# A change to a kernel

A Trainium2 kernel in Tile for eight cores. Each change is traced through the code before it is run; then its result is given, and at the end why.

## The inputs

From the reference program:

~~~python
kernel_name = 'mk_vit_tower_d1_tok_img768_r4_28b017'
~~~

The reference program's inputs, by name, type and shape, before any split over the cores:

~~~text
x: bfloat16 [64, 3, 224, 224]
L0_tok_W: bfloat16 [192, 768]
L0_tok_b: bfloat16 [192]
L0_tok_class_token: bfloat16 [1, 192]
L0_tok_pos_embed: bfloat16 [197, 192]
L0_attn_w_q: bfloat16 [8, 192, 96]
L0_attn_w_k: bfloat16 [8, 192, 96]
L0_attn_w_v: bfloat16 [8, 192, 96]
L0_attn_w_o: bfloat16 [8, 96, 192]
L0_attn_rel_emb: bfloat16 [8, 199, 96, 1]
L0_ffn_qkv_w: bfloat16 [192, 2304]
L0_ffn_qkv_b: bfloat16 [2304]
L0_ffn_q_norm_w: bfloat16 [64]
L0_ffn_q_norm_b: bfloat16 [64]
L0_ffn_k_norm_w: bfloat16 [64]
L0_ffn_k_norm_b: bfloat16 [64]
L0_ffn_wg_w: bfloat16 [192, 10]
L0_ffn_wg0_w: bfloat16 [192, 2]
L0_ffn_wg1_w: bfloat16 [192, 2]
L0_ffn_proj_w: bfloat16 [768, 192]
L0_ffn_proj_b: bfloat16 [192]
~~~

## The kernel

This version passes the check below.

~~~python
import concourse.bass as bass
import concourse.tile as tile
from concourse import mybir
from concourse.masks import make_identity
BF = mybir.dt.bfloat16
F32 = mybir.dt.float32
ACT = mybir.ActivationFunctionType
ALU = mybir.AluOpType
AX = mybir.AxisListType.X
NIMG = 8
NPAIR = 4
NXS = 3
NV1 = 4
NV2 = 3
NRS = 2
SEQ = 197
T = 99
T0 = (0, 98)
KROWS = (98, 99)
D = 192
H1, D1 = 8, 96
H2, D2 = 12, 64
PW = 2 * SEQ
XW = SEQ * 16
PERIOD = 21.0
LN_EPS = 1e-5
GATE_EPS = 1.1920928955078125e-07
def input_shard_spec():
    return {"x": (("core_a", "core_b", "hbm"), None, None, None)}
def kernel(tc, ins, outs):
    nc = tc.nc
    out = outs[0]
    PSUM = bass.MemoryType.PSUM
    with tc.tile_pool(name="const", bufs=1) as cp, \
         tc.tile_pool(name="work", bufs=2) as wp, \
         tc.tile_pool(name="ps", bufs=2, space=PSUM) as psp, \
         tc.tile_pool(name="pm", bufs=4, space=PSUM) as pmp:
        K = Kern(tc, nc, ins, out, cp, wp, psp, pmp)
        K.setup()
        K.run()
class Kern:
    def __init__(self, tc, nc, ins, out, cp, wp, psp, pmp):
        self.tc, self.nc, self.ins, self.out = tc, nc, ins, out
        self.cp, self.wp, self.psp, self.pmp = cp, wp, psp, pmp
        self.la = 0.0
        self.lv = 0.0
        self.lg = 0.0
        self.rings = {"s": (2, []), "m": (4, [])}
    def S(self):
        self.rings["s"][1].append(0.0)
        return self.psp.tile([128, 2, 512], F32, name="ps_s", tag="s")
    def M(self, dt=F32):
        self.rings["m"][1].append(0.0)
        if dt is F32:
            return self.pmp.tile([128, 512], F32, name="ps_m", tag="m")
        return self.pmp.tile([128, 1024], BF, name="ps_mb", tag="m")
    def act(self, out, in_, func, n, **kw):
        self.la += 70 + 0.833 * n
        return self.nc.scalar.activation(out, in_, func, **kw)
    def evac(self, out, in_, n, rate=1.04):
        if self.la + 0.833 * n <= self.lv + rate * n:
            self.act(out, in_, ACT.Copy, n)
        else:
            self.lv += 70 + rate * n
            self.nc.vector.tensor_copy(out, in_)
    def setup(self):
        nc, ins, cp = self.nc, self.ins, self.cp
        nc.scalar.preload_act_table_set("natural_log_exp_and_others")
        wn0 = self.wp.tile([128, 768], BF, name="wn0", tag="P2", bufs=3)
        wn1 = self.wp.tile([64, 768], BF, name="wn1", tag="P2", bufs=3)
        nc.sync.dma_start(out=wn0[:], in_=ins["L0_tok_W"][0:128, :])
        nc.scalar.dma_start(out=wn1[:], in_=ins["L0_tok_W"][128:192, :])
        self.X = []
        for n in range(NXS):
            self.X.append(cp.tile([96, XW], BF, name=f"x{n}"))
        self.load_x(0)
        self.ident = cp.tile([128, 128], BF, name="ident")
        make_identity(nc, self.ident[:])
        for n in range(NXS):
            nc.gpsimd.memset(self.X[n][:, 0:8], 0.0)
        pos = cp.tile([T, 2, D], BF, name="pos")
        brow = cp.tile([T, 2, D], BF, name="brow")
        for t in range(2):
            nc.scalar.dma_start(out=pos[:, t, :], in_=ins["L0_tok_pos_embed"][T0[t]:T0[t] + T, :])
            nc.scalar.dma_start(out=brow[:, t, :], in_=ins["L0_tok_b"][None, :].to_broadcast([T, D]))
        nc.scalar.dma_start(out=brow[0:1, 0, :], in_=ins["L0_tok_class_token"][:, :])
        self.tab = cp.tile([T, 2, D], F32, name="tab")
        nc.vector.tensor_add(self.tab[:], pos[:], brow[:])
        self.load_x(1)
        self.rel = self.wp.tile([100, 2, H1, D1], BF, name="rel", tag="P1", bufs=3)
        nc.scalar.dma_start(out=self.rel[:, 0], in_=ins["L0_attn_rel_emb"][:, 0:100, :, 0].rearrange("h j d -> j h d"))
        nc.scalar.dma_start(out=self.rel[0:99, 1], in_=ins["L0_attn_rel_emb"][:, 100:199, :, 0].rearrange("h j d -> j h d"))
        self.w1 = {}
        for k in "qkv":
            a = cp.tile([96, H1, D1], BF, name=f"w{k}0")
            b = cp.tile([96, H1, D1], BF, name=f"w{k}1")
            src = ins[f"L0_attn_w_{k}"]
            nc.sync.dma_start(out=a[:], in_=src[:, 0:96, :].rearrange("h e d -> e h d"))
            nc.sync.dma_start(out=b[:], in_=src[:, 96:192, :].rearrange("h e d -> e h d"))
            self.w1[k] = (a, b)
        self.wo = cp.tile([128, 6, D], BF, name="wo")
        nc.sync.dma_start(out=self.wo[:], in_=ins["L0_attn_w_o"][:, :, :].rearrange("h d e -> (h d) e").rearrange("(c p) e -> p c e", p=128))
        self.load_x(2)
        W2a = cp.tile([96, 2304], BF, name="w2a")
        W2b = cp.tile([97, 2304], BF, name="w2b")
        nc.sync.dma_start(out=W2a[:], in_=ins["L0_ffn_qkv_w"][0:96, :])
        nc.sync.dma_start(out=W2b[0:96, :], in_=ins["L0_ffn_qkv_w"][96:192, :])
        nc.sync.dma_start(out=W2b[96:97, :], in_=ins["L0_ffn_qkv_b"][None, :])
        ga = cp.tile([96, 14], BF, name="ga")
        gb = cp.tile([97, 14], BF, name="gb")
        nc.gpsimd.memset(gb[:], 0.0)
        for nm, c0, c1 in (("wg1", 0, 2), ("wg0", 2, 4), ("wg", 4, 14)):
            nc.sync.dma_start(out=ga[:, c0:c1], in_=ins[f"L0_ffn_{nm}_w"][0:96, :])
            nc.sync.dma_start(out=gb[0:96, c0:c1], in_=ins[f"L0_ffn_{nm}_w"][96:192, :])
        self.ga, self.gb = ga, gb
        self.W2a, self.W2b = W2a, W2b
        self.wp_ = cp.tile([128, 6, D], BF, name="wproj")
        nc.sync.dma_start(out=self.wp_[:], in_=ins["L0_ffn_proj_w"][:, :].rearrange("(c p) e -> p c e", p=128))
        self.pb = cp.tile([T, D], BF, name="pb")
        nc.sync.dma_start(out=self.pb[:], in_=ins["L0_ffn_proj_b"][None, :].to_broadcast([T, D]))
        nw = cp.tile([128, 3], BF, name="nw")
        for i in range(2):
            for c, nm in enumerate(("q_norm_w", "k_norm_w", "q_norm_b")):
                nc.sync.dma_start(out=nw[64 * i:64 * i + 64, c:c + 1], in_=ins[f"L0_ffn_{nm}"][:, None])
        self.wt = cp.tile([96, 8, D], BF, name="wt")
        wq0 = self.wp.tile([128, 8, 96], BF, name="wq0p", tag="sq")
        wq1 = self.wp.tile([64, 8, 96], BF, name="wq1p", tag="sq")
        nc.scalar.activation(wq0[:].rearrange("p ix (half k) -> p ix half k", half=2), wn0[:].rearrange("p (k half ix) -> p ix half k", half=2, ix=8), ACT.Copy)
        nc.vector.tensor_copy(wq1[:].rearrange("p ix (half k) -> p ix half k", half=2), wn1[:].rearrange("p (k half ix) -> p ix half k", half=2, ix=8))
        for g in range(2):
            ps = self.M(BF)
            for i in range(4):
                ix = 4 * g + i
                for (w, lo, hi) in ((wq0, 0, 128), (wq1, 128, 192)):
                    src = w[:, ix, :]
                    nc.tensor.transpose(ps[0:96, i * D + lo:i * D + hi], src, self.ident[0:hi - lo, 0:hi - lo])
            nc.vector.tensor_copy(self.wt[:, 4 * g:4 * g + 4, :], ps[0:96, 0:4 * D].rearrange("p (i e) -> p i e", e=D))
        self.eps = cp.tile([128, 1], F32, name="eps")
        nc.vector.memset(self.eps[:], LN_EPS)
        self.V1 = []
        self.V2 = []
        for n in range(NV1):
            v = cp.tile([T, 2, H1, 98], BF, name=f"v1_{n}")
            nc.gpsimd.memset(v[:, :, :, 96:97], 1.0)
            self.V1.append(v)
        for n in range(NV2):
            v = cp.tile([T, 2, H2, 66], BF, name=f"v2_{n}")
            nc.gpsimd.memset(v[:, :, :, 64:65], 1.0)
            self.V2.append(v)
        self.nw = nw
        self.Rall = cp.tile([T, NIMG, 2, H1 + H2], F32, name="rall")
        self.recv = [cp.tile([T, 8, 2 * D], BF, name=f"recv{n}") for n in range(NRS)]
    def load_x(self, n):
        nc, x = self.nc, self.ins["x"]
        eng = nc.sync
        for half in range(2):
            st = 16 - 8 * half
            for c in range(3):
                p0 = 48 * half + 16 * c
                eng.dma_start(
                    out=self.X[n % NXS][p0:p0 + 16, st:st + 14 * 224].rearrange("p (y w) -> p y w", w=224),
                    in_=x[n, c].rearrange("(y i) w -> i y w", i=16))
    def setup_bias(self):
        nc, cp = self.nc, self.cp
        es = cp.tile([100, 2, H1], F32, name="es")
        nc.vector.reduce_sum(es[:, 0], self.rel[:, 0], axis=AX)
        nc.vector.reduce_sum(es[0:99, 1], self.rel[0:99, 1], axis=AX)
        idf = cp.tile([100, 100], F32, name="idf")
        make_identity(nc, idf[:])
        ps = self.M()
        nc.tensor.transpose(ps[0:8, 0:100], es[:, 0], idf[:])
        nc.tensor.transpose(ps[0:8, 100:199], es[0:99, 1], idf[0:99, 0:99])
        eb = cp.tile([8, 199], F32, name="eb")
        nc.scalar.activation(eb[:], ps[0:8, 0:199], ACT.Exp)
        rr = cp.tile([8, 394], BF, name="rr")
        nc.vector.tensor_copy(rr[:, 0:97], eb[:, 198:199].to_broadcast([8, 97]))
        nc.vector.tensor_copy(rr[:, 97:296], eb[:, ::-1])
        nc.vector.tensor_copy(rr[:, 296:394], eb[:, 0:1].to_broadcast([8, 98]))
        d1 = nc.dram_tensor("toep_vec", [8, 394], BF)
        d2 = nc.dram_tensor("toep_mat", [8, SEQ, SEQ], BF)
        nc.scalar.dma_start(out=d1[:, :], in_=rr[:])
        nc.scalar.dma_start(out=d2[:, :, :], in_=bass.AP(tensor=d1[:, :].tensor, offset=196, ap=[[394, 8], [-1, SEQ], [1, SEQ]]))
        self.E = cp.tile([T, H1, 2, SEQ], BF, name="E")
        for t in range(2):
            nc.scalar.dma_start(out=self.E[:, :, t, :], in_=d2[:, T0[t]:T0[t] + T, :].rearrange("h k q -> k h q"))
    def setup2(self):
        nc, cp = self.nc, self.cp
        for w, r in ((self.W2a, 96), (self.W2b, 97)):
            v = w[:, 0:1536].rearrange("p (h d) -> p h d", d=64)
            mu = cp.tile([r, 24], F32, name=f"mu{r}")
            nc.vector.reduce_sum(mu[:], v, axis=AX)
            nc.vector.tensor_scalar_mul(mu[:], mu[:], 1.0 / 64)
            nc.vector.tensor_tensor(v, v, mu[:].unsqueeze(2).to_broadcast([r, 24, 64]), ALU.subtract)
        self.Av = cp.tile([128, 1], F32, name="Av")
        self.Bv = cp.tile([128, 1], F32, name="Bv")
        kw = cp.tile([128, 1], F32, name="kw")
        nc.vector.tensor_scalar_mul(kw[:], self.nw[:, 1:2], 0.125)
        nc.vector.tensor_mul(self.Av[:], self.nw[:, 0:1], kw[:])
        nc.vector.tensor_mul(self.Bv[:], self.nw[:, 2:3], kw[:])
        self.selss = cp.tile([128, 3, 32], BF, name="selss")
        nc.gpsimd.memset(self.selss[:], 0.0)
        for s in range(3):
            for i in range(2):
                nc.gpsimd.memset(self.selss[64 * i:64 * i + 64, s, 2 * s + i:2 * s + i + 1], 1.0 / 64)
        i4 = cp.tile([128, 6], BF, name="i4")
        for g in range(4):
            nc.vector.tensor_copy(i4[32 * g:32 * g + 32, :], self.ident[32 * g:32 * g + 32, 32 * g:32 * g + 6])
        self.selb = cp.tile([128, 3, 2, 64], BF, name="selb")
        nc.vector.tensor_copy(self.selb[:], i4[:].rearrange("p (s i) -> p s i", i=2).unsqueeze(3).to_broadcast([128, 3, 2, 64]))
        self.idx = cp.tile([T, 2, 10], F32, name="idx")
        nc.gpsimd.iota(self.idx[:], pattern=[[0, 2], [-1, 10]], base=16, channel_multiplier=0, allow_small_or_imprecise_dtypes=True)
    def ln(self, h, a):
        nc, wp = self.nc, self.wp
        xh = wp.tile([T, 2, D], BF, name=f"xh{a}", bufs=2)
        st = wp.tile([T, 2, 6], F32, name="st", bufs=4)
        mv = wp.tile([T, 2, 2], F32, name="mv", bufs=4)
        rs = wp.tile([T, 2, 1], F32, name="rs", bufs=4)
        for t in range(2):
            nc.vector.bn_stats(st[:, t, :], h[:, t, :])
        for t in range(2):
            nc.vector.bn_aggr(mv[:, t, :], st[:, t, :])
        self.act(rs[:], mv[:, :, 1:2], ACT.Ln, 100, bias=self.eps[0:T, :])
        self.act(rs[:], rs[:], ACT.Exp, 100, scale=-0.5)
        self.lv += 1000
        for t in range(2):
            nc.vector.tensor_scalar(xh[:, t, :], h[:, t, :], mv[:, t, 0:1], rs[:, t, :],
                                    op0=ALU.subtract, op1=ALU.mult)
        return xh
    def xpose(self, xh, ones):
        nc, wp = self.nc, self.wp
        x = wp.tile([97, 2, SEQ], BF, name="xt" + ("b" if ones else "a"), bufs=2)
        if ones:
            nc.gpsimd.memset(x[96:97, 1, :], 1.0)
        ps = self.M(BF)
        for k in range(2):
            for t in range(2):
                r = KROWS[t]
                nc.tensor.transpose(ps[0:96, k * 198 + T0[t]:k * 198 + T0[t] + r], xh[0:r, t, 96 * k:96 * k + 96], self.ident[0:r, 0:r])
        self.lv += 280
        nc.vector.tensor_copy(x[0:96], ps[0:96, 0:396].rearrange("p (i c) -> p i c", c=198)[:, :, 0:SEQ])
        return x[0:96, 0, :], (x[0:97, 1, :] if ones else x[0:96, 1, :])
    def outproj(self, ctxT, w, add, dst):
        nc = self.nc
        po = self.M()
        for t in range(2):
            for c in range(6):
                nc.tensor.matmul(po[0:T, t * D:(t + 1) * D], lhsT=ctxT[:, c, T0[t]:T0[t] + T], rhs=w[:, c, :],
                                 start=c == 0, stop=c == 5)
        self.lv += 465
        nc.vector.tensor_add(dst, po[0:T, 0:2 * D].rearrange("p (t e) -> p t e", e=D), add)
    def ctx_xpose(self, ctx, a):
        nc, wp = self.nc, self.wp
        ctxT = wp.tile([128, 6, SEQ], BF, name=f"ctxT{a}", bufs=1)
        for g in range(2):
            ps = self.M(BF)
            for c in range(3):
                for t in range(2):
                    r = KROWS[t]
                    cc = (3 * g + c) * 128
                    nc.tensor.transpose(ps[:, c * 198 + T0[t]:c * 198 + T0[t] + r], ctx[0:r, t, cc:cc + 128], self.ident[0:r, 0:r])
            self.evac(ctxT[:, 3 * g:3 * g + 3, :], ps[:, 0:594].rearrange("p (c k) -> p c k", k=198)[:, :, 0:SEQ], 591, 0.52)
        return ctxT
    def pre1(self, n):
        nc, wp = self.nc, self.wp
        ps = self.M()
        for t in range(2):
            for ix in range(8):
                a = T0[t] * 16 + ix
                nc.tensor.matmul(ps[0:T, t * D:(t + 1) * D], lhsT=self.X[n % NXS][:, a:a + 16 * (T - 1) + 1:16],
                                 rhs=self.wt[:, ix, :], start=ix == 0, stop=ix == 7)
        h = wp.tile([T, 2, D], F32, name="h", bufs=4)
        self.lv += 465
        nc.vector.tensor_add(h[:], ps[0:T, 0:2 * D].rearrange("p (t e) -> p t e", e=D), self.tab[:])
        self.hs[n] = h
        yield 3072, True
        self.xh[1, n] = self.ln(h, 1)
        if n + NXS < NIMG:
            self.load_x(n + NXS)
        yield 0, True
    def proj1(self, n):
        nc, wp = self.nc, self.wp
        x0, x1 = self.xpose(self.xh.pop((1, n)), False)
        yield 394, True
        qk = wp.tile([D1, H1, 2, SEQ], BF, name="qk1", bufs=3)
        self.qk1[n] = qk
        for hp in range(4):
            ps = self.S()
            for j in range(2):
                h = 2 * hp + j
                for a, k in enumerate("qk"):
                    w0, w1 = self.w1[k]
                    c = slice(a * SEQ, (a + 1) * SEQ)
                    nc.tensor.matmul(ps[0:D1, j, c], lhsT=w0[:, h, :], rhs=x0, start=True, stop=False)
                    nc.tensor.matmul(ps[0:D1, j, c], lhsT=w1[:, h, :], rhs=x1, start=False, stop=True)
            self.evac(qk[:, 2 * hp:2 * hp + 2].rearrange("p h a s -> p h (a s)"), ps[0:D1, :, 0:PW], 788)
            self.mark("qk1", n, hp // 2)
            yield 1576, False
        w0, w1 = self.w1["v"]
        for t in range(2):
            ps = self.S()
            sl = slice(T0[t], T0[t] + T)
            for g in range(2):
                nc.tensor.matmul(ps[0:T, g, 0:384], lhsT=x0[:, sl], rhs=w0[:, 4 * g:4 * g + 4, :], start=True, stop=False)
                nc.tensor.matmul(ps[0:T, g, 0:384], lhsT=x1[:, sl], rhs=w1[:, 4 * g:4 * g + 4, :], start=False, stop=True)
            self.evac(self.V1[n % NV1][:, t, :, 0:96].rearrange("p (g h) d -> p g h d", g=2),
                      ps[0:T, :, 0:384].rearrange("p g (h d) -> p g h d", d=96), 768)
            yield 1536, False
    def scores1(self, n, g):
        nc = self.nc
        qk = self.qk1[n]
        P = self.wp.tile([T, 4, PW], BF, name="P1", bufs=3)
        for j in range(4):
            h = 4 * g + j
            ps = self.M()
            for kt in range(2):
                nc.tensor.matmul(ps[0:T, kt * SEQ:(kt + 1) * SEQ], lhsT=qk[:, h, 1, T0[kt]:T0[kt] + T],
                                 rhs=qk[:, h, 0, :], start=True, stop=True)
            self.act(P[:, j, :], ps[0:T, 0:PW], ACT.Exp, PW, scale=float(D1) ** -0.5)
            if j % 2:
                pp = P[:, j - 1:j + 1, :]
                nc.gpsimd.tensor_tensor(pp, pp, self.E[:, h - 1:h + 1].rearrange("p h t q -> p h (t q)"), ALU.mult)
                self.lg += 1650
            yield 394, False
        self.P[1, n, g] = P
    def values1(self, n, g):
        nc = self.nc
        V, P = self.V1[n % NV1], self.P.pop((1, n, g))
        if g == 0:
            self.ctx[1, n] = self.wp.tile([T, 2, 768], BF, name="ctx1", bufs=2)
        ctx = self.ctx[1, n]
        for qt in range(2):
            po = self.M()
            for j in range(4):
                h = 4 * g + j
                for kt in range(2):
                    r = KROWS[kt]
                    c = kt * SEQ + T0[qt]
                    nc.tensor.matmul(po[0:T, j * 97:(j + 1) * 97], lhsT=P[0:r, j, c:c + T], rhs=V[0:r, kt, h, 0:97],
                                     start=kt == 0, stop=kt == 1)
            pv = po[0:T, 0:388].rearrange("p (h d) -> p h d", d=97)
            r4 = self.Rall[:, n, qt, 4 * g:4 * g + 4]
            nc.vector.reciprocal(r4, pv[:, :, 96])
            self.lv += 600
            nc.vector.tensor_tensor(ctx[:, qt, g * 384:(g + 1) * 384].rearrange("p (h d) -> p h d", d=96),
                                    pv[:, :, 0:96], r4.unsqueeze(2).to_broadcast([T, 4, 96]), ALU.mult)
            yield 776, False
    def finish1(self, n):
        ctxT = self.ctx_xpose(self.ctx.pop((1, n)), 1)
        yield 1182, True
        h = self.wp.tile([T, 2, D], F32, name="h1", bufs=3)
        self.outproj(ctxT, self.wo, self.hs[n][:], h[:])
        self.h1[n] = h
        yield 2304, True
    def gates(self, G):
        nc, wp, e = self.nc, self.wp, self.nc.vector
        m = wp.tile([T, 2, 8], F32, name="gm")
        ex = wp.tile([T, 2, 14], F32, name="gex")
        gt = wp.tile([T, 2, 12], F32, name="gt", bufs=3)
        g22 = G[:, :, 0:4].rearrange("p n (a b) -> p n a b", b=2)
        e.reduce_max(m[:, :, 0:2], g22, axis=AX)
        e.reduce_max(m[:, :, 2:3], G[:, :, 4:14], axis=AX)
        x22 = ex[:, :, 0:4].rearrange("p n (a b) -> p n a b", b=2)
        nc.gpsimd.tensor_tensor(x22, g22, m[:, :, 0:2].unsqueeze(3).to_broadcast([T, 2, 2, 2]), ALU.subtract)
        nc.gpsimd.tensor_tensor(ex[:, :, 4:14], G[:, :, 4:14], m[:, :, 2:3].to_broadcast([T, 2, 10]), ALU.subtract)
        nc.scalar.activation(ex[:], ex[:], ACT.Exp)
        e.reduce_sum(m[:, :, 3:5], x22, axis=AX)
        e.reduce_sum(m[:, :, 5:6], ex[:, :, 4:14], axis=AX)
        e.reciprocal(m[:, :, 3:6], m[:, :, 3:6])
        nc.gpsimd.tensor_tensor(x22, x22, m[:, :, 3:5].unsqueeze(3).to_broadcast([T, 2, 2, 2]), ALU.mult)
        pr = ex[:, :, 4:14]
        nc.gpsimd.tensor_tensor(pr, pr, m[:, :, 5:6].to_broadcast([T, 2, 10]), ALU.mult)
        mk = wp.tile([T, 2, 10], F32, name="gmk")
        mk2 = wp.tile([T, 2, 10], F32, name="gmk2")
        p2 = wp.tile([T, 2, 10], F32, name="gp2")
        for src, dst in ((pr, mk), (p2[:], mk2)):
            e.reduce_max(m[:, :, 6:7], src, axis=AX)
            nc.vector.tensor_tensor(dst[:], src, m[:, :, 6:7].to_broadcast([T, 2, 10]), ALU.is_equal)
            nc.gpsimd.tensor_tensor(dst[:], dst[:], self.idx[:], ALU.mult)
            e.reduce_max(m[:, :, 6:7], dst[:], axis=AX)
            nc.vector.tensor_tensor(dst[:], dst[:], m[:, :, 6:7].to_broadcast([T, 2, 10]), ALU.is_equal)
            if dst is mk:
                e.scalar_tensor_tensor(p2[:], mk[:], -4.0, pr, op0=ALU.mult, op1=ALU.add)
        nc.gpsimd.tensor_tensor(mk[:], mk[:], mk2[:], ALU.add)
        nc.gpsimd.tensor_tensor(pr, pr, mk[:], ALU.mult)
        e.reduce_sum(m[:, :, 7:8], pr, axis=AX)
        e.tensor_scalar_max(m[:, :, 7:8], m[:, :, 7:8], GATE_EPS)
        e.reciprocal(m[:, :, 7:8], m[:, :, 7:8])
        e.scalar_tensor_tensor(gt[:, :, 0:2], ex[:, :, 0:2], 4.0, ex[:, :, 2:3].to_broadcast([T, 2, 2]), op0=ALU.mult, op1=ALU.mult)
        e.scalar_tensor_tensor(m[:, :, 7:8], m[:, :, 7:8], 4.0, ex[:, :, 3:4], op0=ALU.mult, op1=ALU.mult)
        nc.gpsimd.tensor_tensor(gt[:, :, 2:12], pr, m[:, :, 7:8].to_broadcast([T, 2, 10]), ALU.mult)
        return gt
    def pre2(self, n):
        nc, wp = self.nc, self.wp
        h1 = self.h1[n]
        self.xh[2, n] = self.ln(h1, 2)
        hb = wp.tile([T, 2, D], F32, name="h1b", bufs=4)
        nc.gpsimd.tensor_tensor(hb[:], h1[:], self.pb[:].unsqueeze(1).to_broadcast([T, 2, D]), ALU.add)
        self.lg += 900
        self.h1b[n] = hb
        yield 0, True
    def proj2(self, n):
        nc, wp = self.nc, self.wp
        x0, x1 = self.xpose(self.xh.pop((2, n)), True)
        yield 394, True
        qk = wp.tile([128, 3, 4, SEQ], BF, name="qk2", bufs=3)
        self.qk2[n] = qk
        sq = wp.tile([128, 3, 4, SEQ], BF, name="sq", bufs=2)
        self.sq[n] = sq
        for s in range(3):
            ps = self.S()
            for g in range(4):
                c = (4 * s + g) * 128
                dst = ps[:, g // 2, (g % 2) * SEQ:(g % 2 + 1) * SEQ]
                nc.tensor.matmul(dst, lhsT=self.W2a[:, c:c + 128], rhs=x0, start=True, stop=False)
                nc.tensor.matmul(dst, lhsT=self.W2b[:, c:c + 128], rhs=x1, start=False, stop=True)
            src = ps[:, :, 0:PW]
            q = qk[:, s].rearrange("p (b u) t -> p b (u t)", u=2)
            self.evac(q, src, 788)
            if s == 1:
                nc.gpsimd.tensor_tensor(sq[:, s], qk[:, s], qk[:, s], ALU.mult)
                self.lg += 1650
            else:
                self.act(sq[:, s].rearrange("p (b u) t -> p b (u t)", u=2), src, ACT.Square, 788)
            yield 1576, False
        G = wp.tile([T, 2, 14], F32, name="G")
        for t in range(2):
            ps = self.S()
            sl = slice(T0[t], T0[t] + T)
            for g in range(2):
                nc.tensor.matmul(ps[0:T, g, 0:384], lhsT=x0[:, sl], rhs=self.W2a[:, 1536 + 384 * g:1920 + 384 * g], start=True, stop=False)
                nc.tensor.matmul(ps[0:T, g, 0:384], lhsT=x1[:, sl], rhs=self.W2b[:, 1536 + 384 * g:1920 + 384 * g], start=False, stop=True)
            nc.tensor.matmul(ps[0:T, 1, 384:398], lhsT=x0[:, sl], rhs=self.ga[:], start=True, stop=False)
            nc.tensor.matmul(ps[0:T, 1, 384:398], lhsT=x1[:, sl], rhs=self.gb[:], start=False, stop=True)
            self.evac(self.V2[n % NV2][:, t, :, 0:64].rearrange("p (g h) d -> p g h d", g=2),
                      ps[0:T, :, 0:384].rearrange("p g (h d) -> p g h d", d=64), 768)
            nc.vector.tensor_copy(G[:, t, :], ps[0:T, 1, 384:398])
            self.lv += 80
            yield 1564, False
        self.G[n] = G
    def norm2(self, n):
        nc, wp = self.nc, self.wp
        sq, qk = self.sq.pop(n), self.qk2[n]
        ss = self.M()
        for s in range(3):
            for g in range(4):
                nc.tensor.matmul(ss[32 * g:32 * g + 32, 0:SEQ], lhsT=self.selss[:, s, :], rhs=sq[:, s, g, :],
                                 start=s == 0, stop=s == 2)
        lnv = wp.tile([128, SEQ], F32, name="lnv", bufs=2)
        rs = wp.tile([128, SEQ], BF, name="rsq", bufs=2)
        self.act(lnv[:], ss[:, 0:SEQ], ACT.Ln, SEQ, bias=self.eps[:])
        self.act(rs[:], lnv[:], ACT.Exp, SEQ, scale=-0.5)
        yield 591, True
        for ss_ in ((0, 1), (2,)):
            w = len(ss_)
            pa, pb = self.S(), self.S()
            for s in ss_:
                for g in range(4):
                    c = (s % 2) * SEQ
                    nc.tensor.matmul((pa, pb)[g // 2][:, g % 2, c:c + SEQ], lhsT=self.selb[32 * g:32 * g + 32, s].rearrange("p i d -> p (i d)"),
                                     rhs=rs[32 * g:32 * g + 32, :], start=True, stop=True, tile_position=(32 * g, 0))
            for half, pt in ((0, pa), (1, pb)):
                q = qk[:, ss_[0]:ss_[0] + w, 2 * half:2 * half + 2, :].rearrange("p s b t -> p b s t")
                self.lv += 60 + 410 * w
                nc.vector.tensor_tensor(q, pt[:, :, 0:w * SEQ].rearrange("p b (s t) -> p b s t", t=SEQ), q, ALU.mult)
            yield 197 * w * 2, ss_ == (2,)
        qv = qk[:].rearrange("p s g t -> p (s g) t")[:, 0:6, :]
        self.lv += 400
        nc.vector.tensor_scalar(qv, qv, self.Av[:], self.Bv[:], op0=ALU.mult, op1=ALU.add)
        self.mark("qk2", n, 0)
        yield 0, True
        self.gt[n] = self.gates(self.G.pop(n))
        self.lv += 1500
        self.lg += 1500
        yield 0, True
    def scores2(self, n, g):
        nc = self.nc
        qk = self.qk2[n][:].rearrange("p s g t -> p (s g) t")
        P = self.wp.tile([T, 6 * PW + 32], BF, name="P2", bufs=3)
        nc.gpsimd.memset(P[:, 6 * PW:], 0.0)
        for hp in range(3):
            j = 3 * g + hp
            ps = (self.M(), self.M())
            for kt in range(2):
                for u in range(2):
                    nc.tensor.matmul(ps[u][0:T, kt * SEQ:(kt + 1) * SEQ], lhsT=qk[64 * u:64 * u + 64, 6 + j, T0[kt]:T0[kt] + T],
                                     rhs=qk[64 * u:64 * u + 64, j, :], start=True, stop=True)
            for u in range(2):
                c = (2 * hp + u) * PW
                self.act(P[:, c:c + PW], ps[u][0:T, 0:PW], ACT.Exp, PW)
            yield 394, False
        self.P[2, n, g] = P
    def values2(self, n, g):
        nc, wp = self.nc, self.wp
        V, P, gt = self.V2[n % NV2], self.P.pop((2, n, g)), self.gt[n]
        if g == 0:
            self.ctx[2, n] = wp.tile([T, 2, 768], BF, name="ctx2", bufs=2)
        ctx = self.ctx[2, n]
        for qt in range(2):
            po = self.M()
            for j in range(6):
                h = 6 * g + j
                for kt in range(2):
                    r = KROWS[kt]
                    c = j * PW + kt * SEQ + T0[qt]
                    nc.tensor.matmul(po[:, j * 65:(j + 1) * 65], lhsT=P[0:r, c:c + 128], rhs=V[0:r, kt, h, 0:65],
                                     start=kt == 0, stop=kt == 1)
            pv = po[0:T, 0:390].rearrange("p (h d) -> p h d", d=65)
            r6 = self.Rall[:, n, qt, 8 + 6 * g:14 + 6 * g]
            nc.vector.reciprocal(r6, pv[:, :, 64])
            f6 = wp.tile([T, 6], F32, name="f6", bufs=4)
            nc.vector.tensor_mul(f6[:], r6, gt[:, qt, 6 * g:6 * g + 6])
            self.lv += 700
            nc.vector.tensor_tensor(ctx[:, qt, g * 384:(g + 1) * 384].rearrange("p (h d) -> p h d", d=64),
                                    pv[:, :, 0:64], f6[:].unsqueeze(2).to_broadcast([T, 6, 64]), ALU.mult)
            yield 780, False
    def finish2(self, n):
        ctxT = self.ctx_xpose(self.ctx.pop((2, n)), 2)
        yield 1182, True
        ob = self.wp.tile([T, 2, D], BF, name="ob", bufs=2)
        self.outproj(ctxT, self.wp_, self.h1b[n][:], ob[:])
        self.send(n, ob)
        yield 2304, True
    def send(self, n, ob):
        nc, tc = self.nc, self.tc
        rv = self.recv[n % NRS][:]
        with tc.collective(replica_groups=[list(range(8))], shared_outs=[rv], sems=1) as cc:
            cc.remote_dma_broadcast_einops(rv, ob[:].rearrange("p t e -> p (t e)"), remote_sem=cc.sems[0], repeat="R p f -> S p R f")
            cc.wait_inc(cc.sems[0], 16, acquire=[rv])
        o = self.out.rearrange("(r n) s e -> n s r e", n=NIMG)[n]
        for t in range(2):
            r = KROWS[t]
            nc.sync.dma_start(out=o[T0[t]:T0[t] + r], in_=rv[0:r, :, t * D:(t + 1) * D])
    def mark(self, *key):
        self.marks.append(key)
    def run(self):
        self.hs, self.h1, self.h1b, self.qk1, self.qk2, self.gt = {}, {}, {}, {}, {}, {}
        self.P, self.ctx, self.xh, self.sq, self.G = {}, {}, {}, {}, {}
        self.marks = []
        done = {}
        self.done = done
        I = range(NIMG)
        U = [(n, g) for n in I for g in range(2)]
        def unit(u, d):
            u = 2 * u[0] + u[1] - d
            return (u // 2, u % 2)
        kinds = {
            "pre1": (-14, "m", [(n,) for n in I], self.pre1, lambda n: [("fin1", n - 4), ("proj1", n - 2)]),
            "proj1": (0, "s", [(n,) for n in I], self.proj1,
                      lambda n: [("pre1", n), ("sc1", n - 3, 1), ("va1", n - NV1, 1)]),
            "sc1": (8, "m", U, self.scores1, lambda n, g: [("qk1", n, g), ("va1",) + unit((n, g), 3)]),
            "va1": (11, "m", U, self.values1, lambda n, g: [("proj1", n), ("sc1", n, g), ("fin1", n - 2)]),
            "fin1": (21, "m", [(n,) for n in I], self.finish1, lambda n: [("va1", n, 1), ("pre2", n - 3)]),
            "pre2": (24, "m", [(n,) for n in I], self.pre2, lambda n: [("fin1", n), ("fin2", n - 4), ("proj2", n - 2)]),
            "proj2": (28, "s", [(n,) for n in I], self.proj2,
                      lambda n: [("pre2", n), ("sc2", n - 3, 1), ("va2", n - NV2, 1), ("norm2", n - 2)]),
            "norm2": (36, "s", [(n,) for n in I], self.norm2, lambda n: [("proj2", n), ("va2", n - 3, 1)]),
            "sc2": (42, "m", U, self.scores2, lambda n, g: [("qk2", n, 0), ("va2",) + unit((n, g), 3)]),
            "va2": (45, "m", U, self.values2, lambda n, g: [("sc2", n, g), ("norm2", n), ("fin2", n - 2)]),
            "fin2": (55, "m", [(n,) for n in I], self.finish2, lambda n: [("va2", n, 1)]),
        }
        live = {k: [0, None, 0.0, 0] for k in kinds}
        tpe = 0.0
        clk = {"a": 0.0, "v": 0.0, "g": 0.0}
        first = {"setup_bias": False, "setup2": False}
        while True:
            cand = []
            for k, (t0, ring, items, gen, deps) in kinds.items():
                st = live[k]
                if st[0] >= len(items):
                    continue
                it = items[st[0]]
                if st[1] is None:
                    ds = [d for d in deps(*it) if d[1] >= 0]
                    if any(d not in done for d in ds):
                        continue
                    ready = max([done[d] for d in ds], default=0.0)
                else:
                    ready = st[2]
                nb, rel = self.rings[ring]
                if len(rel) >= nb:
                    ready = max(ready, rel[-nb])
                sub = it[1] * 4.0 if len(it) > 1 else 0.0
                cand.append((max(ready, tpe + 30.0), t0 + PERIOD * it[0] + sub + 0.5 * st[3], k, it))
            if not cand:
                break
            start, _, k, it = min(cand)
            if k == "sc1" and not first["setup_bias"]:
                first["setup_bias"] = True
                self.setup_bias()
            if k == "proj2" and not first["setup2"]:
                first["setup2"] = True
                self.setup2()
            st = live[k]
            if st[1] is None:
                st[1] = kinds[k][3](*it)
            before = (self.la, self.lv, self.lg)
            n0 = {r: len(v[1]) for r, v in self.rings.items()}
            res = next(st[1], None)
            if res is None:
                done[(k,) + it] = max(st[2], st[4] if len(st) > 4 else 0.0)
                live[k] = [st[0] + 1, None, 0.0, 0]
                continue
            cols, wait = res
            if cols:
                start = max(start, tpe)
                tpe = start + cols * 0.53
            end = start + cols * 0.53
            for e, b, a in zip("avg", before, (self.la, self.lv, self.lg)):
                if a > b:
                    clk[e] = end = max(clk[e], end + 130) + (a - b)
            for r, (nb, rel) in self.rings.items():
                for i in range(n0[r], len(rel)):
                    rel[i] = end
            for m in self.marks:
                done[m] = end
            self.marks.clear()
            st[2] = end if wait else start
            st[3] += 1
            st[4:] = [max(end, st[4] if len(st) > 4 else 0.0)]
        assert all(live[k][0] == len(kinds[k][2]) for k in kinds)
~~~

## The check

Each version is built for the chip and then run in the instruction-level simulator with its race detector on. The run must end, and the outputs must be finite and agree with the reference within bounds. A version can fail by a data race, a semaphore race, a deadlock, NaN or inf, wrong values, a read of memory that it has not written, or a refusal by the build. The simulator fills memory that was never written with NaN and refuses most reads of bytes that still belong to an earlier tile. Tile gives a tile its slot at its first write; tiles of one tag take their slots in the order in which the code first writes them, while other ready work may be reordered; a deadlock over slots is found when the kernel is built.

## Change 1, to the kernel above

~~~diff
--- before.py
+++ after.py
@@ -92,12 +92,9 @@
         nc.scalar.dma_start(out=self.rel[0:99, 1], in_=ins["L0_attn_rel_emb"][:, 100:199, :, 0].rearrange("h j d -> j h d"))
         self.w1 = {}
         for k in "qkv":
-            a = cp.tile([96, H1, D1], BF, name=f"w{k}0")
-            b = cp.tile([96, H1, D1], BF, name=f"w{k}1")
-            src = ins[f"L0_attn_w_{k}"]
-            nc.sync.dma_start(out=a[:], in_=src[:, 0:96, :].rearrange("h e d -> e h d"))
-            nc.sync.dma_start(out=b[:], in_=src[:, 96:192, :].rearrange("h e d -> e h d"))
-            self.w1[k] = (a, b)
+            w = cp.tile([96, H1, 2, D1], BF, name=f"w{k}")
+            nc.sync.dma_start(out=w[:], in_=ins[f"L0_attn_w_{k}"].rearrange("h (p c) d -> p h c d", c=2))
+            self.w1[k] = (w[:, :, 0, :], w[:, :, 1, :])
         self.wo = cp.tile([128, 6, D], BF, name="wo")
         nc.sync.dma_start(out=self.wo[:], in_=ins["L0_attn_w_o"][:, :, :].rearrange("h d e -> (h d) e").rearrange("(c p) e -> p c e", p=128))
         self.load_x(2)
@@ -173,16 +170,14 @@
         eb = cp.tile([8, 199], F32, name="eb")
         nc.scalar.activation(eb[:], ps[0:8, 0:199], ACT.Exp)
         rr = cp.tile([8, 394], BF, name="rr")
-        nc.vector.tensor_copy(rr[:, 0:97], eb[:, 198:199].to_broadcast([8, 97]))
-        nc.vector.tensor_copy(rr[:, 97:296], eb[:, ::-1])
-        nc.vector.tensor_copy(rr[:, 296:394], eb[:, 0:1].to_broadcast([8, 98]))
+        nc.vector.tensor_copy(rr[:, 0:97], eb[:, 0:1].to_broadcast([8, 97]))
+        nc.vector.tensor_copy(rr[:, 97:296], eb[:])
+        nc.vector.tensor_copy(rr[:, 296:394], eb[:, 198:199].to_broadcast([8, 98]))
         d1 = nc.dram_tensor("toep_vec", [8, 394], BF)
-        d2 = nc.dram_tensor("toep_mat", [8, SEQ, SEQ], BF)
         nc.scalar.dma_start(out=d1[:, :], in_=rr[:])
-        nc.scalar.dma_start(out=d2[:, :, :], in_=bass.AP(tensor=d1[:, :].tensor, offset=196, ap=[[394, 8], [-1, SEQ], [1, SEQ]]))
         self.E = cp.tile([T, H1, 2, SEQ], BF, name="E")
         for t in range(2):
-            nc.scalar.dma_start(out=self.E[:, :, t, :], in_=d2[:, T0[t]:T0[t] + T, :].rearrange("h k q -> k h q"))
+            nc.scalar.dma_start(out=self.E[:, :, t, :], in_=bass.AP(tensor=d1[:, :].tensor, offset=T0[t], ap=[[1, T], [394, 8], [1, SEQ]]))
     def setup2(self):
         nc, cp = self.nc, self.cp
         for w, r in ((self.W2a, 96), (self.W2b, 97)):
@@ -235,7 +230,7 @@
         for k in range(2):
             for t in range(2):
                 r = KROWS[t]
-                nc.tensor.transpose(ps[0:96, k * 198 + T0[t]:k * 198 + T0[t] + r], xh[0:r, t, 96 * k:96 * k + 96], self.ident[0:r, 0:r])
+                nc.tensor.transpose(ps[0:96, k * 198 + T0[t]:k * 198 + T0[t] + r], xh[0:r, t, 96 * k:96 * k + 96] if ones else xh[0:r, t, k:k + 191:2], self.ident[0:r, 0:r])
         self.lv += 280
         nc.vector.tensor_copy(x[0:96], ps[0:96, 0:396].rearrange("p (i c) -> p i c", c=198)[:, :, 0:SEQ])
         return x[0:96, 0, :], (x[0:97, 1, :] if ones else x[0:96, 1, :])
@@ -258,7 +253,8 @@
                     r = KROWS[t]
                     cc = (3 * g + c) * 128
                     nc.tensor.transpose(ps[:, c * 198 + T0[t]:c * 198 + T0[t] + r], ctx[0:r, t, cc:cc + 128], self.ident[0:r, 0:r])
-            self.evac(ctxT[:, 3 * g:3 * g + 3, :], ps[:, 0:594].rearrange("p (c k) -> p c k", k=198)[:, :, 0:SEQ], 591, 0.52)
+            src = ps[:, 0:594].rearrange("p (c k) -> p c k", k=198)[:, :, 0:SEQ]
+            self.evac(ctxT[:, 3 * g:3 * g + 3, :], src[:, :, ::-1] if a == 1 else src, 591, 0.52)
         return ctxT
     def pre1(self, n):
         nc, wp = self.nc, self.wp
@@ -293,7 +289,8 @@
                     nc.tensor.matmul(ps[0:D1, j, c], lhsT=w0[:, h, :], rhs=x0, start=True, stop=False)
                     nc.tensor.matmul(ps[0:D1, j, c], lhsT=w1[:, h, :], rhs=x1, start=False, stop=True)
             self.evac(qk[:, 2 * hp:2 * hp + 2].rearrange("p h a s -> p h (a s)"), ps[0:D1, :, 0:PW], 788)
-            self.mark("qk1", n, hp // 2)
+            if hp % 2:
+                self.mark("qk1", n, hp // 2)
             yield 1576, False
         w0, w1 = self.w1["v"]
         for t in range(2):
@@ -314,7 +311,7 @@
             ps = self.M()
             for kt in range(2):
                 nc.tensor.matmul(ps[0:T, kt * SEQ:(kt + 1) * SEQ], lhsT=qk[:, h, 1, T0[kt]:T0[kt] + T],
-                                 rhs=qk[:, h, 0, :], start=True, stop=True)
+                                 rhs=qk[:, h, 0, ::-1], start=True, stop=True)
             self.act(P[:, j, :], ps[0:T, 0:PW], ACT.Exp, PW, scale=float(D1) ** -0.5)
             if j % 2:
                 pp = P[:, j - 1:j + 1, :]
@@ -608,9 +605,13 @@
             for e, b, a in zip("avg", before, (self.la, self.lv, self.lg)):
                 if a > b:
                     clk[e] = end = max(clk[e], end + 130) + (a - b)
+                    if e == "v":
+                        free = end
+                elif e == "v":
+                    free = end
             for r, (nb, rel) in self.rings.items():
                 for i in range(n0[r], len(rel)):
-                    rel[i] = end
+                    rel[i] = free
             for m in self.marks:
                 done[m] = end
             self.marks.clear()
~~~

### Trace

1. Hunks in order.
 - `setup`: the pairs `w{k}0`, `w{k}1` become one tile `w{k}` [96, 8, 2, 96], filled by one DMA per k.
 - `setup_bias`: `rr` is filled forwards rather than reversed, `d2` goes, and `E` is loaded straight from `d1` with a hand-built pattern.
 - `xpose`: with `ones` false, the input is a step-2 slice.
 - `ctx_xpose`: for a == 1 the evacuation reads PSUM with its last dim reversed.
 - `proj1`: the mark `("qk1", n, ·)` is set only after odd hp.
 - `scores1`: the moving operand is q reversed.
 - `run`: ring release times use `free` rather than `end`.

2. Weights. `rearrange("h (p c) d -> p h c d", c=2)` puts e = 2p + c at partition p, slot c. 192 = 96·2, so the shapes [96, 8, 2, 96] agree on both sides. In the source, c (step 96) and d (step 1) join into runs of 192 elements. `self.w1[k]` then holds views: `w0[:, h, :]` is 96 contiguous columns of even rows e, and `w1` holds the odd rows. For v, `w0[:, 4 * g:4 * g + 4, :]` is [96, 4, 96] with head step 192, which gives 384 columns into `ps[0:T, g, 0:384]`, still within one bank. Bytes per partition: 8·2·96·2 = 3072, equal to the old pair at 1536 each, so space does not move.

3. Does the activation side follow the same split? `xh[0:r, t, k:k + 191:2]`: k = 0 gives 0:191:2, that is 0, 2, …, 190, 96 elements. k = 1 gives 1:192:2, that is 1, …, 191, 96 elements, ending inside D = 192. The transpose therefore puts e = 2p + k at partition p of half k. `x0` meets `w0` (c = 0) and `x1` meets `w1` (c = 1), so the contraction covers each e once. The slice is conditional on `ones`; `proj2` passes True and keeps 96-blocks, matching `W2a`, `W2b`. No other code reads the `xta` tile. The output columns in PSUM (k·198 + T0[t]) are unchanged.

4. Toeplitz values. Old: `rr[97 + j] = eb[198 - j]`, and `d2[h, k, q] = rr[196 - k + q]`, hence eb[clip(99 + k − q)]. New: `rr[i] = eb[clip(i − 97)]`: 0..96 hold eb[0], 97..295 hold eb[0..198], 296..393 hold eb[198]. `E[p, h, t, c]` reads offset T0[t] + p + 394h + c, with k = T0[t] + p, hence eb[clip(k + c − 97)]. Setting c = 196 − q gives eb[clip(99 + k − q)], the same value. E is thus the old table with its query axis reversed.
 Checks: k = 0, q = 0 is c = 196, eb[99] in both. k = 196, q = 0 is c = 196, rr[392] = eb[198]; old eb[clip(295)] = eb[198]. k = 0, q = 196 is c = 0, rr[0] = eb[0]; old clip(−97) = 0. The largest index in a row is 98 + 98 + 196 = 392, under 394, so no head runs into the next.

5. Is the load ordered and legal? The removed `d2` write and read carried waits for d1→d2→E; now d1→E remains. Two DMAs on the scalar queue are not ordered by the queue, as the Trainium skill's DMA page says, so a semaphore wait is needed. The writer is `dma_start(out=d1[:, :], in_=rr[:])`, the reader names `d1[:, :].tensor`, the same tensor in the same form of access that the removed line used; Tile's read-after-write tracking supplies the wait. Source rows overlap, but only a destination must name each element once; `E[:, :, t, :]` is [99, 8, 197], one write per element, with partitions on dim 0. Its last dim is contiguous.

6. Does every user of the score columns follow the reversal? `rhs=qk[:, h, 0, ::-1]` starts at element 196 and steps −1 for 197 elements, inside q and clear of k. Score column kt·197 + c now means q = 196 − c. P is multiplied by `E[:, h - 1:h + 1]` flattened as (t q): column t·197 + c, the same meaning. `values1` takes c0 = kt·197 + T0[qt], 99 columns: qt = 0 gives c = 0..98, qt = 1 gives c = 98..196. Keys remain unreversed on partitions, so `V[0:r, kt, h, 0:97]` still pairs. The ctx row p of qt is c = T0[qt] + p, and its reciprocal column is from the same row.

7. Undoing it: `ctx_xpose` writes t = 0 rows 0..97 to columns 0..97, t = 1 rows 0..98 to 98..196 of each 198-block. `src` keeps 0:197, then `[:, :, ::-1]` reads 196..0, so ctxT column s holds c = 196 − s, that is q = s. Column 197 stays outside. Residual `self.hs[n][:]` is in natural order and matches. For a == 2 nothing is reversed in either place. bf16 reads from PSUM at element-aligned addresses are legal on both ACT and VectorE, and the start 196·2 bytes is aligned. The step is negative on TensorE and in PSUM; the old `eb[:, ::-1]` shows the slice form exists, and the access stays in its bank.

8. The mark. hp = 0, 1 cover heads 0..3, so `("qk1", n, 0)` after hp = 1 comes after all four were evacuated; `("qk1", n, 1)` after hp = 3 covers 4..7. `scores1(n, 0)` reads heads 0..3. The earlier mark after hp = 0 would have admitted heads 2 and 3 before their write; the new condition is stronger. Could it starve the emission loop? `proj1` n waits on pre1 n, sc1(n−3, 1) and va1(n−4, 1), none of which needs qk1 of n, so the marks always arrive.

9. `free`. The zip order is a, v, g. On v, either branch assigns `free = end`, so it is always defined and excludes only GpSimd time. GpSimd reads no PSUM here, so that is a sensible model. It changes only the order in which code is emitted, not real waits. Can a new order break slots? The deps are emission facts, not times: P1 (3 slots) waits va1 three units back; qk1 (3) sc1(n−3, 1); V1 (4) va1(n−4, 1); xh1 (2) proj1 n−2; h (4) fin1 n−4; ctx1 (2) fin1 n−2; qk2, gt, sq, G, h1, h1b likewise have matching deps. `rel` under tag P1 is read in `setup_bias`, emitted before the first sc1. PSUM tiles of both rings are written and evacuated within one yield step, so no interleaving holds one while another waits.

10. Weighing. The three permutations (even/odd e, reversed q, forward rr) each close at both ends, the guard became stricter, and the scheduling edit has no correctness role. The riskiest access is the direct `E` load from `d1`, closed by its largest index 392 < 394 and by the tracked d1 write. A residual doubt is the builder's handling of negative steps on the matmul operand. The forecast is a pass.

Verdict before the run: it passes the check (chance of passing: 88 in 100).

### Result

The version passed the check.

## Why change 1 passed

A near version read memory that it had not written, or went out of bounds:

~~~text
concourse.bass_interp.WorkerFailure: Worker process crashed during simulation: 1 (exit code 1), 2 (exit code 1), 3 (exit code 1), 4 (exit code 1), 5 (exit code 1), 6 (exit code 1), 7 (exit code 1), 8 (exit code 1)
Worker 1 raised RuntimeError: Attempt to read data for sbuf tensor qk1_743 (id: 93) accessed memory that's uninitialized
(The other workers' errors are in this exception's `raised`, and on stderr.)
~~~

From that version to this one (the hunks that bear on the fault; 5 others are left out):

~~~diff
--- before.py
+++ after.py
@@ -294,5 +290,6 @@
                     nc.tensor.matmul(ps[0:D1, j, c], lhsT=w1[:, h, :], rhs=x1, start=False, stop=True)
             self.evac(qk[:, 2 * hp:2 * hp + 2].rearrange("p h a s -> p h (a s)"), ps[0:D1, :, 0:PW], 788)
-            self.mark("qk1", n, hp // 2)
+            if hp % 2:
+                self.mark("qk1", n, hp // 2)
             yield 1576, False
         w0, w1 = self.w1["v"]
~~~

The place that could most easily break is emission order. Each pass of `run` emits one step of a generator, and a read gets a Tile dependency only on a write that the code issues before the read. `scores1` at g = 0 reads heads 0 to 3 of `qk1`; `proj1` writes two heads per hp, so heads 2 and 3 exist only after hp = 1.

The line that keeps this right is `if hp % 2:` before `self.mark("qk1", n, hp // 2)`. Now `("qk1", n, 0)` enters `done` after hp = 1, and `("qk1", n, 1)` after hp = 3, when all heads of that g are written.

The near version marked after every hp, so hp = 0 already admitted `sc1`. Its message, a read of `qk1_743` that "accessed memory that's uninitialized", fits heads of that g read before `proj1` emitted their write; the exact heads are likely, since the message does not name them. The starting kernel has the same early mark and passes: there `rel[i] = end` included GpSimd time, so modelled ring times likely kept `sc1` behind. The near version already has `rel[i] = free`, which lets `sc1` run earlier. The rule comes from the code and the message.

The trace in hindsight. The forecast was right. Step 8 decided it, naming heads 2 and 3 and the early mark. Step 9 is false in "not real waits": a read emitted before its write gets no wait on that write, so emission order sets them. Step 10 is false in "the scheduling edit has no correctness role": the near version holds `free` with the old mark and fails, while the starting kernel with `end` and the same mark passes. The table indices (392 under 394), the 3072 bytes and the slot guards recount correctly. The pass settles, for the simulator, the doubt about `::-1` on a matmul operand and on a PSUM read; on a chip both are not run.

To carry over. When a cost model decides the order in which a Tile kernel emits its steps, check that each readiness mark is set only after every slice its reader touches has been written, because a change to the modelled times can expose a mark that was set too early.
